# A change to a kernel

A Trainium2 kernel in raw Bass. Each change is traced through the code before it is run; then its result is given, and at the end why.

## The inputs

From the reference program:

~~~python
kernel_name = 'mk_xattn_ffn_d4_seqx_r8_cc85b9'
~~~

The reference program's inputs, by name, type and shape:

~~~text
x: float32 [32, 64, 128]
ctx_1024: float32 [32, 64, 128]
mask_Bx1xSxS2_ik0: int32 [32, 1, 64, 64]
L0_ffn_w1: float32 [512, 128]
L0_ffn_conv_w: float32 [512, 1, 3]
L0_ffn_conv_b: float32 [512]
L0_ffn_w2: float32 [128, 512]
L1_xattn_Wk: float32 [128, 128]
L1_xattn_Wq: float32 [128, 128]
L1_xattn_Wv: float32 [128, 128]
L1_xattn_Wu: float32 [128, 128]
L1_xattn_bu: float32 [128]
L1_ffn_Wg: float32 [128, 8]
L1_ffn_bg: float32 [8]
L1_ffn_W1: float32 [8, 128, 512]
L1_ffn_b1: float32 [8, 512]
L1_ffn_W2: float32 [8, 512, 128]
L1_ffn_b2: float32 [8, 128]
L2_xattn_Wq: float32 [16, 128, 8]
L2_xattn_Wk: float32 [16, 128, 8]
L2_xattn_Wv: float32 [16, 128, 8]
L2_xattn_Wo: float32 [128, 128]
L2_xattn_bo: float32 [128]
L2_ffn_phi: float32 [128, 64, 32]
L2_ffn_W: float32 [64, 128, 128]
L2_ffn_b: float32 [64, 128]
L3_xattn_Wq: float32 [128, 128]
L3_xattn_bq: float32 [128]
L3_xattn_Wk: float32 [128, 128]
L3_xattn_bk: float32 [128]
L3_xattn_Wv: float32 [128, 128]
L3_xattn_bv: float32 [128]
L3_xattn_Wo: float32 [128, 128]
L3_xattn_bo: float32 [128]
L3_ffn_proj_w: float32 [6, 128]
L3_ffn_anchors: float32 [6, 6]
L3_ffn_routing_temp: float32 []
L3_ffn_w1: float32 [6, 128, 64]
L3_ffn_w2: float32 [6, 64, 128]
~~~

## The kernel

This version passes the check below. Parts that the changes do not touch are left out, as marked.

~~~python
from contextlib import ExitStack
import concourse.bass as bass
from concourse import mybir
F32 = mybir.dt.float32
BF16 = mybir.dt.bfloat16
I32 = mybir.dt.int32
ALU = mybir.AluOpType
ACT = mybir.ActivationFunctionType
AX = mybir.AxisListType
B, S, D = 32, 64, 128
N = B * S
T = N // 128
G = 4
TILES = 39
# ... lines 15 to 19 left out
class Step:
    ended = []
    def __init__(self, nc, name):
        self.nc, self.name, self.ctx, self.own = nc, name, ExitStack(), []
# ... lines 24 to 28 left out
    def sb(self, name, shape, dt=F32):
        return self.ctx.enter_context(self.nc.sbuf_tensor(f"{self.name}_{name}", shape, dt))
    def ps(self, name, shape, dt=F32):
        return self.ctx.enter_context(self.nc.psum_tensor(f"{self.name}_{name}", shape, dt))
    def sem(self, name):
        made = self.ctx.enter_context(self.nc.semaphore(f"{self.name}_{name}"))
        self.own.append(made.num)
        return made
    def block(self):
        return self.ctx.enter_context(self.nc.Block())
class Norm:
    def __init__(self, nc, core, st, name, banks, by_quarters=False):
        self.nc, self.core, self.banks, self.by_quarters = nc, core, banks, by_quarters
# ... lines 42 to 54 left out
    def normalise(self, dve, g):
# ... lines 56 to 61 left out
        for t in (4 * g, 4 * g + 1):
            nc.vector.tensor_scalar(xn[:, t, :], x[:, t, :], self.meanvar[:, t, 0:1], self.rstd[:, t:t + 1],
                                    ALU.subtract, ALU.mult).then_inc(self.xn_v, 1)
    def rows(self, g):
        return self.core.l1_xq[:, :, 8 * g:8 * g + 8, :].rearrange("p q b k -> p b q k"), \
            self.banks[g].rearrange("p (b q k) -> p b q k", q=4, k=16)
    def take_v(self, dve, g):
        dve.wait_ge(self.turned_done, g + 1)
        out, own = self.rows(g) if self.by_quarters else (self.core.xnT[:, 512 * g:512 * g + 512], self.banks[g])
        self.nc.vector.tensor_copy(out, own).then_inc(self.xnT_v, 1)
# ... lines 72 to 82 left out
    def take_a(self, act, g):
        act.wait_ge(self.turned_done, g + 1)
        out, own = self.rows(g) if self.by_quarters else (self.core.xnT[:, 512 * g:512 * g + 512], self.banks[g])
        self.nc.scalar.activation(out, own, ACT.Copy).then_inc(self.xnT_a, 1)
# ... lines 87 to 93 left out
class Queries:
    def __init__(self, nc, core, st, w, norm, banks, kT, own_values, values, ring):
        self.nc, self.core, self.w, self.norm, self.banks = nc, core, w, norm, banks
        self.kT, self.own_values, self.values, self.ring = kT, own_values, values, ring
        self.qT = core.xn[:].rearrange("p t d -> p (t d)")
        self.q_made, self.q_taken, self.zeroed = (st.sem(f"{w['name']}_{s}") for s in ("q_made", "q_taken", "zeroed"))
    def ask(self, pe, g):
        self.norm.ready(pe, g)
        self.nc.tensor.matmul(self.banks[g], self.w["Wq"][:], self.core.xnT[:, 512 * g:512 * g + 512], start=True, stop=True).then_inc(self.q_made, 1)
# ... lines 103 to 108 left out
    def lay_apart(self, pool):
        nc, T_, DK = self.nc, T, 8
        apart = self.values.rearrange("p (t m b g d) -> p t m b g d", t=T_, m=8, b=2, g=2)
        nc.gpsimd.memset(self.values, 0.0).then_inc(self.zeroed, 1)
        pool.wait_ge(self.zeroed, 1)
        for g in range(2):
            rows = slice(64 * g, 64 * g + 64)
            own = self.own_values[rows].rearrange("p (t b m d) -> p b t m d", b=2, m=8, d=DK)
# ... lines 117 to 122 stand in the diff
    own = kT[:, 128 * t:128 * t + 128].unsqueeze(1).broadcast_to([128, 8, 128])
    return nc.gpsimd.tensor_tensor(out.rearrange("p (h s) -> p h s", h=8), own, core.head_of[:].unsqueeze(2).broadcast_to([128, 8, 128]), ALU.mult)
def first_norm(nc, core, name):
    x = core.x
    with Step(nc, name) as st:
        norm = Norm(nc, core, st, name, [st.ps(f"turned{i}", [128, 512])[:] for i in range(G)])
# ... lines 129 to 134 left out
        def _(dve):
            dve.wait_ge(core.loaded["x"], 16)
# ... lines 137 to 146 left out
            norm.take_v(dve, 2)
            norm.take_v(dve, 3)
        @block.gpsimd
# ... lines 150 to 156 stand in the diff
            norm.begin()
            for g in range(G):
                norm.deviate(act, g)
# ... lines 160 to 165 left out
        def _(pe):
            pe.wait_ge(core.loaded["consts"], core.consts_count)
            for g in range(G):
                norm.turn(pe, g)
def warp(nc, core):
    ctxT, xnT, R = core.ctxT, core.xnT, 16
    W = S + 1
    costs_dram = nc.dram_tensor("costs", [B, S, S], F32, kind="Internal").ap()
    with Step(nc, "warp") as st:
# ... lines 175 to 184 left out
        seen = st.sb("seen", [128, S])
# ... lines 186 to 237 left out
        def _(pool):
# ... lines 239 to 245 left out
            pool.wait_ge(core.loaded["bias"], 16)
            nc.gpsimd.tensor_copy(core.bias_parts[:], core.conv_bias[:]).then_inc(part_step, 1)
            pool.wait_ge(part_step, 1)
            nc.gpsimd.tensor_tensor(rest[:, 0, :], core.conv_bias[:], core.bias_parts[:], ALU.subtract).then_inc(part_step, 1)
# ... lines 250 to 252 left out
            nc.gpsimd.tensor_tensor(rest[:, 1, :], rest[:, 0, :], parts[:, 0, :], ALU.subtract).then_inc(part_step, 1)
# ... lines 254 to 261 left out
            pool.wait_ge(core.loaded["biases"], 16)
# ... lines 263 to 265 left out
            nc.gpsimd.tensor_tensor(core.biases[:], core.biases[:], core.bias16[:], ALU.subtract).then_inc(split_step, 1)
# ... lines 267 to 270 left out
            nc.gpsimd.tensor_tensor(core.biases[low], core.biases[low], core.bias16[low], ALU.subtract).then_inc(split_step, 1)
# ... lines 272 to 274 left out
        def _(act):
            for k in range(2):
                half = slice(1024 * k, 1024 * k + 1024)
                nc.scalar.activation(xsq[:, half], xnT[:, half], ACT.Square).then_inc(xsq_done, 1)
# ... lines 279 to 284 left out
            nc.scalar.activation(cq.rearrange("p q b k -> p b q k"), ctxT[:].rearrange("p (b q k) -> p b q k", q=4, k=16),
                                 ACT.Copy).then_inc(cq_done, 1)
            act.wait_ge(core.loaded["l1"], core.l1["loads"])
            for g in range(G):
                act.wait_ge(part_done, 2 * g + 1)
                nc.scalar.activation(core.l1_asked[:, g, :, 1], by_head(dist_ps[0]), ACT.Copy).then_inc(v_read, 1)
# ... lines 291 to 294 left out
                nc.scalar.activation(by_head_keys[:, g], by_head(dist_ps[1]), ACT.Copy).then_inc(k_read, 1)
            act.wait_ge(values_set, 1)
            for g in range(G):
                act.wait_ge(keys_turned, g + 1)
                for i in range(2):
                    rows = slice(64 * i, 64 * i + 64)
# ... lines 301 to 303 left out
            for n, w in enumerate((core.l3, core.l2)):
                act.wait_ge(core.loaded[w["name"]], w["loads"])
                if n:
                    act.wait_ge(kept_out, 16)
                for c in range(8):
                    act.wait_ge(early_made, 8 * n + c + 1)
                    nc.scalar.activation(core.early[:, 512 * c:512 * c + 512], moved[2 + c % 2][:].rearrange("p k d -> p (k d)"),
                                         ACT.Identity, bias=(w["bk"] if c < G else core.zero)[:, 0:1]).then_inc(early_taken, 1)
            act.wait_ge(bias_made, 1)
            nc.scalar.activation(core.biases[:, 2, :], last_bias, ACT.Copy).then_inc(bias_taken, 1)
        @block.tensor
        def _(pe):
# ... lines 316 to 333 left out
            pe.wait_ge(core.loaded["taps"], 16)
# ... lines 335 to 337 left out
            pe.wait_ge(core.loaded["l1"], core.l1["loads"])
# ... lines 339 to 355 left out
            for n, w in enumerate((core.l3, core.l2)):
                pe.wait_ge(core.loaded[w["name"]], w["loads"])
                of_parity = w["Wv"][:].rearrange("p (m g d) -> p g m d", g=2, d=8)
                for c in range(8):
# ... lines 360 to 364 left out
                    else:
                        for b in range(8):
                            own = ctxT[:, 512 * (c - G) + S * b:512 * (c - G) + S * b + S]
# ... lines 368 to 385 left out
            for g in range(G):
                for k in range(4):
# ... lines 388 to 390 left out
                    for h in range(2):
                        half = slice(S * h, S * h + S)
# ... lines 393 to 396 left out
        def _(dve):
# ... lines 398 to 405 left out
            for k in range(2):
                half = slice(8 * k, 8 * k + 8)
# ... lines 408 to 433 left out
            for i in range(S):
                q, r = divmod(i, R)
                P = quarter(q)
# ... lines 437 to 466 left out
            for k in range(S):
                q, r = divmod(S - 1 - k, R)
                P = quarter(q)
# ... lines 470 to 487 left out
            for g in range(G):
                dve.wait_ge(moved_done, g + 1)
                for h in range(2):
                    half = slice(S * h, S * h + S)
                    xs = core.x[half, 4 * g:4 * g + 4, :]
                    nc.vector.tensor_tensor(xs, moved[2 * (g % 2) + h][half], xs, ALU.add).then_inc(added, 1)
def bit_ffn(nc, core):
    H, C = 512, 4
    x, xn = core.x, core.xn
    with Step(nc, "bit") as st:
# ... lines 498 to 511 left out
        step = st.sb("step", [128, T])
# ... lines 513 to 518 left out
        up = [st.ps(f"up{i}", [128, H]) for i in range(3)]
# ... lines 520 to 526 left out
        up_done, h_done = st.sem("up_done"), st.sem("h_done")
        peak_done, step_done, per_done = st.sem("peak_done"), st.sem("step_done"), st.sem("per_done")
        raised_done, whole_done, scale_done = st.sem("raised_done"), st.sem("whole_done"), st.sem("scale_done")
# ... lines 530 to 550 left out
        def _(pe):
# ... lines 552 to 558 left out
            def raise_tile(t):
# ... lines 560 to 569 left out
                last.then_inc(up_done, 1)
# ... lines 571 to 614 left out
        def _(act):
# ... lines 616 to 623 left out
            def take_in(g):
                act.wait_ge(turned_done, g + 1)
                mine = slice(8 * g, 8 * g + 8)
                nc.scalar.activation(inT[:, 1, mine, :], turned[:], ACT.Copy).then_inc(inT_done, 1)
                nc.scalar.activation(inT[:, 0, mine, 1:S], turned[:, :, 0:S - 1], ACT.Copy).then_inc(inT_done, 1)
                nc.scalar.activation(inT[:, 2, mine, 0:S - 1], turned[:, :, 1:S], ACT.Copy).then_inc(inT_done, 1)
            def bend(t):
                act.wait_ge(up_done, t + 1)
                if t >= 3:
                    act.wait_ge(raised_done, t - 2)
                nc.scalar.activation(h[t % 3][:], up[t % 3][:], ACT.Silu).then_inc(h_done, 1)
            def take_out(t):
# ... lines 636 to 638 left out
                nc.scalar.activation(wholeT[t % 2][:], wholeT_ps[t % 2][:], ACT.Copy).then_inc(wholeT_taken, 1)
# ... lines 640 to 671 left out
        def _(dve):
# ... lines 673 to 705 left out
            def measure(t):
                dve.wait_ge(h_done, t + 1)
                own = slice(t, t + 1)
                nc.vector.tensor_reduce(peak[:, own], h[t % 3][:], AX.X, ALU.max, apply_absolute_value=True).then_inc(peak_done, 1)
                dve.wait_ge(peak_done, t + 1)
                nc.vector.tensor_scalar(step[:, own], peak[:, own], EPS, 1.0 / 127.0, ALU.max, ALU.mult).then_inc(step_done, 1)
                dve.wait_ge(step_done, t + 1)
                nc.vector.reciprocal(per[:, own], step[:, own]).then_inc(per_done, 1)
                nc.vector.tensor_scalar_mul(scale[:, own], step[:, own], core.bit_mean[:, 1:2]).then_inc(scale_done, 1)
# ... lines 715 to 717 left out
                nc.vector.tensor_scalar(raised[t % 2][:], h[t % 3][:], per[:, own], ROUND, ALU.mult, ALU.add).then_inc(raised_done, 1)
                dve.wait_ge(raised_done, t + 1)
# ... lines 720 to 764 left out
            norm.normalise(dve, 3)
            norm.take_v(dve, 3)
            for g in (1, 3):
# ... lines 768 to 774 stand in the diff
    with Step(nc, name) as st:
        under = [st.sb(f"under{p}", [128, 16]) for p in range(2)]
        shifted = [st.sb(f"shifted{p}", [128, KEEP, S]) for p in range(2)]
# ... lines 778 to 782 left out
        scores = [st.ps(f"score{p}", S16) for p in range(2)]
        turned = [st.ps(f"turned{j}", [128, 4, 128]) for j in range(2)]
        mix = st.ps("mix", [128, 512])
        out = st.ps("out", [128, 512])
# ... lines 787 to 793 left out
        both = [bank[:].rearrange("p n s -> p (n s)") for bank in scores]
# ... lines 795 to 798 left out
        def _(sp):
            for dst, source, sem in loads:
                sp.dma_start(dst, source).then_inc(sem, 16)
        @block.gpsimd
        def _(pool):
            def spread_keys(t):
                if t >= 4:
                    pool.wait_ge(score_done, t - 3)
                spread(keys[t % 4], t).then_inc(keys_done, 1)
            def share(t):
                pool.wait_ge(inv_done, t + 1)
                nc.gpsimd.tensor_tensor(prob[t % 4][:], prob[t % 4][:], inv[t % 2][:].unsqueeze(2).broadcast_to(S16),
                                        ALU.mult).then_inc(share_done, 1)
            for t in range(prepared, 3):
                spread_keys(t)
# ... lines 814 to 819 stand in the diff
        def _(pe):
            def score_tile(t):
                if t >= prepared:
# ... lines 823 to 845 left out
            def put_out(t):
# ... lines 847 to 849 left out
                output(out, mixedT[t % 2]).then_inc(out_done, 1)
# ... lines 851 to 865 left out
            for g in range(G):
                if g == 2:
                    norm.turn(pe, 3)
                if read:
                    norm.ready(pe, g)
                    read(pe, g, mix).then_inc(read_done, 1)
        @block.scalar
        def _(act):
# ... lines 874 to 889 left out
            def take_turned(t, j, ready, done):
# ... lines 891 to 893 left out
                nc.scalar.activation(probT[t % 2][:, 4 * j:4 * j + 4, :], turned[j][:], ACT.Copy).then_inc(done, 1)
# ... lines 895 to 922 left out
        def _(dve):
# ... lines 924 to 928 left out
            def shift(t):
                dve.wait_ge(top_done, t + 1)
                nc.vector.tensor_tensor(shifted[t % 2][:], scores[t % 2][:, 0:KEEP, :],
                                        under[t % 2][:, 0:KEEP].unsqueeze(2).broadcast_to([128, KEEP, S]), ALU.add).then_inc(shifted_done, 1)
# ... lines 933 to 983 left out
def spread_sets(nc, core, out, t):
    return nc.gpsimd.tensor_tensor(out, core.l1_keys[:, t // 4].rearrange("p j h d q -> p (j h d q)"),
                                   core.tile_of[:, t % 4:t % 4 + 1].broadcast_to([128, 16 * S]), ALU.mult)
def l1_attention(nc, core, loads):
    H = 8
    wu, asked, values = core.l1["Wu"], core.l1_asked, core.l1_values
    normed = (core.xn[:].rearrange("p t d -> p (t d)"), core.xnT[:])
    ring = [normed[p // 2][:, 1024 * (p % 2):1024 * (p % 2) + 1024] for p in range(4)]
    def score(out, own, t):
        own = own.rearrange("p (j h s) -> p h j s", j=2, h=H)
        for h in range(H):
            last = nc.tensor.matmul(out[:, 2 * h:2 * h + 2, :], asked[:, t // 4, h].rearrange("p a d q -> p (a d q)"),
                                    own[:, h], start=True, stop=True)
        return last
    def output(out, mixedT):
# ... lines 999 to 1003 left out
    def route_group(pe, g, bank):
        if g == 0:
            pe.wait_ge(core.loaded["gate"], 32)
        for t in range(4 * g, 4 * g + 4):
            last = nc.tensor.matmul(bank[:, 8 * t:8 * t + 8], core.xnT[:, 128 * t:128 * t + 128], core.Wg[:], start=True, stop=True)
        return last
# ... lines 1010 to 1017 stand in the diff
    equal = st.sb("equal", [128, T, E])
    rank = st.sb("rank", [128, T])
    pick = [st.sb(f"pick{i}", [128, T, E]) for i in range(2)]
    rest = st.sb("rest", [128, T, E])
    step = st.sem("choose_step")
    n = 0
    wide = lambda v: v.unsqueeze(2).broadcast_to([128, T, E])
    for i, src in enumerate((logits, rest)):
        nc.vector.tensor_reduce(top[:, i, :], src[:], AX.X, ALU.max).then_inc(step, 1)
        dve.wait_ge(step, n + 1)
        nc.vector.tensor_tensor(equal[:], src[:], wide(top[:, i, :]), ALU.is_equal).then_inc(step, 1)
# ... lines 1029 to 1033 left out
        nc.vector.tensor_tensor(pick[i][:], equal[:], wide(rank[:]), ALU.is_equal).then_inc(step, 1)
# ... lines 1035 to 1041 left out
    nc.vector.tensor_tensor(share[:, 0], top[:, 1], top[:, 0], ALU.subtract).then_inc(act_exp[0], 1)
# ... lines 1043 to 1054 left out
def moe_storage(nc, core):
    E, F, C, a = 8, 512, 4, core.a
    life = core.moe_life = ExitStack()
    room = lambda name, shape, dt=F32: life.enter_context(nc.sbuf_tensor(f"moe_{name}", shape, dt))
    core.moe_w1, core.moe_w2 = room("w1", [128, E, F]), room("w2", [128, E, C * D])
    core.sums = room("sums", [128, 2, 128], BF16)
    core.count, core.block_no, core.lane, core.spare_row = room("count", [128, 128]), room("block_no", [128, 2 * T]), room("lane", [128, 1]), room("spare_row", [128, TILES])
    core.moe_in = life.enter_context(nc.semaphore("moe_in"))
# ... lines 1063 to 1065 left out
def moe(nc, core):
    E, F, C, M = 8, 512, 4, 2 * T
    a, x, xn, xnT = core.a, core.x, core.xn, core.xnT
    rows_dram = nc.dram_tensor("moe_rows", [N, D], F32, kind="Internal").ap()
    back_dram = nc.dram_tensor("moe_back", [2 * N + 128 * TILES, D], F32, kind="Internal").ap()
# ... lines 1071 to 1077 stand in the diff
        share = st.sb("share", [128, 4, T])
        tiles, ends, starts, one = st.sb("tiles", [128, E]), st.sb("ends", [128, E]), st.sb("starts", [128, E]), st.sb("one", [128, E])
        number, numbers, place = st.sb("number", [128, T, E]), st.sb("numbers", [128, 2, T, E]), st.sb("place", [128, M])
        tile_of, lane_of = st.sb("tile_no", [128, M]), st.sb("lane_no", [128, M])
        past, of_tile, expert = st.sb("past", [1, TILES, E]), st.sb("of_tile", [1, TILES]), st.sb("expert_no", [1, TILES], I32)
        tables = core.l1_values[:].rearrange("p b q i k -> p (b q i k)").bitcast(BF16)
        lanes = tables[:, 0:128 * M].rearrange("p (m s) -> p m s", m=M)
        rows = tables[:, 128 * M:128 * M + 2 * TILES * M].rearrange("p (m v j) -> p m v j", m=M, v=2)
        equals = st.sb("equals", [128, M, TILES], BF16)
        held, second, spare = st.sb("held", [128, TILES]), st.sb("second", [128, TILES]), st.sb("spare", [128, TILES])
        source, target = st.sb("source", [128, TILES], I32), st.sb("target", [128, TILES], I32)
        taken = [xn[:, r, :] for r in range(RING)]
        takenT = [st.sb(f"takenT{r}", [128, 128]) for r in range(2)]
        rings = st.sb("rings", [128, 8, F])
        raised, hidden = [rings[:, r, :] for r in range(3)], [rings[:, 3 + r, :] for r in range(3)]
        hiddenT = [rings[:, 6 + r, :].rearrange("p (c s) -> p c s", c=C) for r in range(2)]
        given = [xnT[:, 128 * r:128 * r + 128] for r in range(RING)]
        b2 = st.sb("b2", [128, E, D])
        down = [st.ps(f"down{r}", [128, 512]) for r in range(2)]
        up = [st.ps(f"up{r}", [128, F]) for r in range(2)]
        turned = [st.ps(f"turned{r}", [128, C, 128]) for r in range(2)]
        step, lows_done, equal_done = st.sem("step"), st.sem("lows_done"), st.sem("equal_done")
# ... lines 1100 to 1102 left out
        gathered, scattered = core.gathered, core.scattered
        takenT_made, takenT_done, up_done = st.sem("takenT_made"), st.sem("takenT_done"), st.sem("up_done")
        raised_done, hidden_done = st.sem("raised_done"), st.sem("hidden_done")
        turned_done, hiddenT_done = st.sem("turned_done"), st.sem("hiddenT_done")
# ... lines 1107 to 1113 stand in the diff
        core.l2_values, core.l2_ring = values, [ring[:, 1024 * n:1024 * n + 1024] for n in range(4)]
        core.l2_queries = queries = Queries(nc, core, st, core.l2, norm, [bank[:] for bank in moved + down], core.early[:, 0:N],
                                            core.early[:, N:2 * N], values, core.l2_ring)
# ... lines 1117 to 1121 left out
        def bring_back(queue, k):
            for r in range(RING):
                queue.wait_ge(scattered[r], 16 * len(range(r, TILES, RING)))
# ... lines 1125 to 1136 left out
        def _(pool):
            def gather(i):
                if i >= RING:
                    pool.wait_ge(takenT_made, i - RING + 1)
                nc.gpsimd.indirect_dma_start(taken[i % RING], None, rows_dram, bass.IndirectOffsetOnAxis(source[:, i:i + 1], 0)).then_inc(gathered[i % RING], 16)
            def scatter(i):
# ... lines 1143 to 1152 stand in the diff
                gather(i)
            for i in range(TILES):
# ... lines 1155 to 1166 stand in the diff
                pe.wait_ge(gathered[i % RING], 16 * (i // RING + 1))
                if i >= 2:
                    pe.wait_ge(takenT_done, i - 1)
                nc.tensor.transpose(moved[i % 2][:, 0:128], taken[i % RING], core.ident[:]).then_inc(takenT_made, 1)
            def raise_tile(i):
                pe.wait_ge(takenT_done, i + 1)
                if i >= 2:
                    pe.wait_ge(raised_done, i - 1)
                nc.tensor.matmul(up[i % 2][:], takenT[i % 2][:], core.moe_w1[:, bass.ds(experts[i], 1), :].rearrange("p e f -> p (e f)"),
                                 start=True, stop=True).then_inc(up_done, 1)
            def turn_hidden(i):
                pe.wait_ge(hidden_done, i + 1)
# ... lines 1179 to 1209 left out
            def learn(number):
                own = slice(len(experts), len(experts) + number)
# ... lines 1212 to 1229 left out
            pe.wait_ge(core.loaded["l2"], core.l2["loads"])
            pe.wait_ge(raised_done, TILES)
            norm.turn(pe, 0)
            norm.turn(pe, 1)
            pe.wait_ge(hiddenT_done, TILES)
            norm.turn(pe, 2)
            pe.wait_ge(takenT_done, TILES)
            pe.wait_ge(given_done, TILES)
# ... lines 1238 to 1243 left out
        def _(act):
# ... lines 1245 to 1251 left out
            def bend(i):
                act.wait_ge(raised_done, i + 1)
                if i >= 3:
                    act.wait_ge(turned_done, i - 2)
                nc.scalar.activation(hidden[i % 3], raised[i % 3], ACT.Silu).then_inc(hidden_done, 1)
            def take_hidden(i):
# ... lines 1258 to 1260 left out
                nc.scalar.activation(hiddenT[i % 2], turned[i % 2][:], ACT.Copy).then_inc(hiddenT_done, 1)
            for i in range(TILES + 2):
                if there(i - 2):
                    take_hidden(i - 2)
# ... lines 1265 to 1270 stand in the diff
                act.wait_ge(back_in[0][g], 16)
                for t in range(4 * g, 4 * g + 4):
                    last = nc.scalar.activation(back[:, 0, t, :], back[:, 0, t, :], ACT.Copy, scale=share[:, 3, t:t + 1])
# ... lines 1274 to 1291 left out
        def _(dve):
# ... lines 1293 to 1300 left out
            dve.wait_ge(core.loaded["first8"], 16)
# ... lines 1302 to 1312 left out
            nc.vector.tensor_tensor(share[:, 0], top[:, 1], top[:, 0], ALU.subtract).then_inc(gap_done, 1)
# ... lines 1314 to 1327 left out
            for q in range(4):
                own = slice(8 * q, 8 * q + 8)
                nc.vector.tensor_tensor(equals[:, own, :], core.count[:, 0:TILES].unsqueeze(1).broadcast_to([128, 8, TILES]),
                                        tile_of[:, own].unsqueeze(2).broadcast_to([128, 8, TILES]), ALU.is_equal).then_inc(equal_done, 1)
# ... lines 1332 to 1358 left out
            def take_rows(i):
                dve.wait_ge(takenT_made, i + 1)
                if i >= 2:
                    dve.wait_ge(up_done, i - 1)
                nc.vector.tensor_copy(takenT[i % 2][:], moved[i % 2][:, 0:128]).then_inc(takenT_done, 1)
            def bias(i):
                dve.wait_ge(up_done, i + 1)
                if i >= 3:
                    dve.wait_ge(hidden_done, i - 2)
                nc.vector.tensor_tensor(raised[i % 3], up[i % 2][:], b1[:, bass.ds(experts[i], 1), :].rearrange("p e f -> p (e f)"),
                                        ALU.add).then_inc(raised_done, 1)
            def give(i):
                dve.wait_ge(down_done, i + 1)
                if i >= RING:
                    dve.wait_ge(scattered[i % RING], 16 * (i // RING))
# ... lines 1374 to 1377 left out
            for i in range(TILES + 3):
                if there(i + 1):
                    take_rows(i + 1)
                if there(i):
                    bias(i)
                if there(i - 3):
                    give(i - 3)
                if there(i + 3):
                    learn(i + 3)
                if i == 2:
                    dve.wait_ge(exp_done, 1)
                    done(nc.vector.tensor_scalar_add(share[:, 2], share[:, 1], 1.0))
# ... lines 1390 to 1395 stand in the diff
                    last = nc.vector.scalar_tensor_tensor(x[:, t, :], back[:, 1, t, :], share[:, 2, t:t + 1], x[:, t, :], ALU.mult, ALU.add)
                last.then_inc(added, 1)
                dve.wait_ge(added, g + 1)
                dve.wait_ge(weighed, g + 1)
                nc.vector.tensor_tensor(x[:, 4 * g:4 * g + 4, :], x[:, 4 * g:4 * g + 4, :], back[:, 0, 4 * g:4 * g + 4, :],
                                        ALU.add).then_inc(x_done, 1)
                dve.wait_ge(x_done, g + 1)
# ... lines 1403 to 1412 left out
def head_attention(nc, core, name, w, masked, queries, next_norm, **read):
    qT, values = queries.qT, queries.values.rearrange("p (t m w) -> p t m w", t=T, m=8)
    def score(out, keys, t):
        keys = keys.rearrange("p (a b s) -> p a b s", a=8, b=2)
        for r in range(2):
            rows = slice(64 * r, 64 * r + 64)
            for b in range(2):
                own = qT[rows, 128 * t + 64 * b:128 * t + 64 * b + 64]
                last = nc.tensor.matmul(out[64 * b:64 * b + 64, 8 * r:8 * r + 8, :], own, keys[rows, :, b, :],
                                        start=True, stop=not masked)
        if masked:
            hidden = core.mask_bias[:, S * t:S * t + S].unsqueeze(1).broadcast_to([128, 8, S])
            for r in range(2):
                last = nc.tensor.matmul(out[:, 8 * r:8 * r + 8, :], core.ident16[:], hidden, start=False, stop=True)
        return last
    def output(out, mixedT):
        for i in range(2):
            for b in range(2):
                nc.tensor.matmul(out[64 * b:64 * b + 64, 0:128], mixedT[:, i, 64 * b:64 * b + 64], w["Wo"][:, b, i, :],
# ... lines 1432 to 1438 stand in the diff
    E = 6
    def code_group(pe, g, bank):
        if g == 0:
            pe.wait_ge(core.loaded["code"], core.code_loads)
        for t in range(4 * g, 4 * g + 4):
            last = nc.tensor.matmul(bank[:, E * t:E * t + E], core.xnT[:, 128 * t:128 * t + 128], core.code_w[:], start=True, stop=True)
        return last
    def take_codes(act, bank):
        nc.scalar.activation(core.code[:], bank[:, 0:T * E].rearrange("p (t e) -> p t e", e=E), ACT.Tanh, scale=1.0 / 0.3)
    head_attention(nc, core, "l3", core.l3, False, core.l3_queries, "ln7", read=code_group, on_act=take_codes)
def soft_moe(nc, core):
    a = core.a
    I, SC, P4 = 8, 256, 4
    with Step(nc, "soft") as st:
# ... lines 1453 to 1455 left out
        spread = [core.l3_ring[:].rearrange("p (t s) -> p t s", t=T), st.sb("spread1", [128, T, SC])]
# ... lines 1457 to 1468 left out
        own = st.sb("own", [128, I, T])
# ... lines 1470 to 1496 left out
        core.l3_queries = queries = Queries(nc, core, st, core.l3, norm, [flat(swap_ps), flat4(expert_ps[0]), flat4(expert_ps[1]), flat(mix_ps)],
                                            kept[:, 0:N], kept[:, N:2 * N], core.l3_values[:], [core.l3_ring[:, 1024 * n:1024 * n + 1024] for n in range(4)])
# ... lines 1499 to 1511 left out
        def _(pe):
            def logits(j, k):
# ... lines 1514 to 1543 left out
            def fill_slots(i, g):
# ... lines 1545 to 1550 left out
                for tt in range(2):
                    t = 2 * g + tt
                    for h in range(2):
                        rows = slice(64 * h, 64 * h + 64)
# ... lines 1555 to 1584 left out
            pe.wait_ge(core.loaded["phi"], 16)
            pe.wait_ge(core.loaded["halves"], 16)
# ... lines 1587 to 1750 left out
        def _(dve):
            def survey(j, k):
                dve.wait_ge(logit_taken, 8 * j + k + 1)
                here = spread[j % 2][:, 2 * k:2 * k + 2, :]
                nc.vector.tensor_reduce(own[:, j, 2 * k:2 * k + 2], here, AX.X, ALU.max, negate=True).then_inc(own_done, 1)
                if k == 1:
                    if j:
                        dve.wait_ge(tall_done, j)
                    nc.vector.tensor_tensor(high[:], spread[j % 2][:, 0:2, :], here, ALU.max).then_inc(high_step, 1)
# ... lines 1760 to 1762 left out
            def conclude(j):
# ... lines 1764 to 1768 left out
                if j:
                    nc.vector.tensor_tensor(neg[:, j, :], neg[:, j - 1, :], own[:, j, :], ALU.min).then_inc(neg_done, 1)
                    dve.wait_ge(neg_done, j + 1)
                    nc.vector.tensor_tensor(gap[:, j, :], neg[:, j, :], neg[:, j - 1, :], ALU.subtract).then_inc(gap_done, 1)
                else:
                    nc.vector.tensor_copy(neg[:, 0, :], own[:, 0, :]).then_inc(neg_done, 1)
# ... lines 1775 to 1779 left out
            def lower_first(k):
                dve.wait_ge(peak_done, 1)
                dve.wait_ge(comb_done, k + 1)
                nc.vector.tensor_tensor(spread[0][:, quarter(k), :], spread[0][:, quarter(k), :], wide(peak),
                                        ALU.subtract).then_inc(low_done, 1)
# ... lines 1785 to 1933 left out
            norm.take_v(dve, 2)
            norm.normalise(dve, 3)
            norm.take_v(dve, 3)
# ... lines 1937 to 1952 stand in the diff
        gap_done, exp_done, route_done = st.sem("gap_done"), st.sem("exp_done"), st.sem("route_done")
        up_done, hidden_done, scaled_done = st.sem("up_done"), st.sem("hidden_done"), st.sem("scaled_done")
        turned_done, hiddenT_done = st.sem("turned_done"), st.sem("hiddenT_done")
# ... lines 1956 to 1962 left out
                sp.dma_start(core.a["out"].rearrange("(t h) s d -> (h s) t d", h=2)[:, 4 * g:4 * g + 4, :],
                             x[:, 4 * g:4 * g + 4, :]).then_inc(stored, 16)
            sp.wait_ge(stored, 16 * G)
# ... lines 1966 to 1974 stand in the diff
                    pe.wait_ge(hiddenT_done, t - 1)
                for c in range(P):
                    last = nc.tensor.transpose(turned[t % 2][:, c, :], hidden[:, t, 2 * c:2 * c + 2, :].rearrange("p e h -> p (e h)"), core.ident[:])
                last.then_inc(turned_done, 1)
            def lower_tile(t):
# ... lines 1980 to 1983 left out
                for c in range(P):
                    last = nc.tensor.matmul(down[g % 2][:, k, :], hiddenT[t % 2][:, c, :], core.code_w2[:, c, :], start=(c == 0), stop=(c == P - 1))
                last.then_inc(down_done, 1)
            for i in range(T + AHEAD + 1):
                if there(i):
                    raise_tile(i)
                if there(i - AHEAD):
                    turn_tile(i - AHEAD)
                if there(i - AHEAD - 1):
                    lower_tile(i - AHEAD - 1)
        @block.vector
        def _(dve):
# ... lines 1996 to 2010 stand in the diff
            dve.wait_ge(route_done, 1)
            def scale(t):
                dve.wait_ge(hidden_done, t + 1)
                nc.vector.tensor_tensor(hidden[:, t], hidden[:, t], core.code_route[:, t, :].unsqueeze(2).broadcast_to([128, E, HID]),
# ... lines 2015 to 2021 left out
                    add(t // 4 - 1)
            add(G - 1)
        @block.scalar
# ... lines 2025 to 2044 stand in the diff
    load("ways", core.columns[:], a["columns"])
    load("ways", core.batch_of[:], a["batch_of"])
    core.bit_mean = sb("bit_mean", [128, 2])
    core.tap_w = sb("tap_w", [128, 3, 512])
    core.bit_w2 = sb("bit_w2", [128, 512], BF16)
    core.bias_parts = sb("bias_parts", [65, 512], BF16)
    core.ones16 = sb("ones16", [65, 128], BF16)
    core.bias16 = sb("bias16", [65, 3, D], BF16)
    core.Wg, core.bg = sb("Wg", [128, 8]), sb("bg", [128, 8])
    core.first8, core.gates = sb("first8", [128, 8]), sb("gates", [128, T, 8])
# ... lines 2055 to 2076 left out
    core.head_of = sb("head_of", [128, 8])
    load("head_of", core.head_of[:], a["head_of"])
    core.mask = sb("mask", [128, T, S], I32)
    core.mask_bias = sb("mask_bias", [128, T * S], BF16)
# ... lines 2081 to 2085 left out
    core.parity, core.tile_of = sb("parity", [128, 2]), sb("tile_of", [128, 4])
    load("l1", core.parity[:], a["parity"])
    load("l1", core.tile_of[:], a["tile_of"])
    core.l1_xq = core.xnT[:].rearrange("p (q b k) -> p q b k", q=4, k=16)
    core.code_loads = 16 * 6
    core.code_w, core.code_temp = sb("code_w", [128, 6]), sb("code_temp", [128, 1])
    core.code_w1, core.code_w2 = sb("code_w1", [128, 384]), sb("code_w2", [128, 3, D])
    core.anchors, core.first6 = sb("anchors", [128, 6, 6]), sb("first6", [128, 6])
    core.code_route, core.code = sb("code_route", [128, T, 6]), sb("code", [128, T, 6])
# ... lines 2095 to 2098 left out
    core.halves = sb("halves", [128, 128])
    core.phi = sb("phi", [128, 16, 128])
    load("halves", core.halves[:], a["halves"])
    load("phi", core.phi[:], a["soft_phi"].rearrange("c d s -> d c s"))
def layout(v):
# ... lines 2104 to 2109 left out
    batch, half = np.arange(128)[:, None, None] % B, np.arange(2)[:, None]
# ... lines 2111 to 2139 left out
    for key in ("l2", "l3"):
        apart = np.zeros((4, 2, 2, 8, 2, 2, D), np.float32)
# ... lines 2142 to 2169 left out
    for at, sem in enumerate(done):
# ... lines 2171 to 2173 left out
def build(nc, a):
    core = Core()
    with ExitStack() as life:
        def sb(name, shape, dt=F32):
            return life.enter_context(nc.sbuf_tensor(name, shape, dt))
        core.x = sb("x_tok", [128, T, D])
        core.xflat = core.x[:].rearrange("p t d -> p (t d)")
        core.xn = sb("xn_tok", [128, T, D])
        core.xnT = sb("xnT", [128, N])
        core.ctxT = sb("ctxT", [128, N])
        core.ident = sb("ident", [128, 128])
        core.ones = sb("ones", [128, 128])
        core.eps = sb("eps", [128, 1])
        core.gathered = [life.enter_context(nc.semaphore(f"gathered{r}")) for r in range(8)]
        core.scattered = [life.enter_context(nc.semaphore(f"scattered{r}")) for r in range(8)]
        core.a = a
        core.loaded = {}
        loads = []
        def load(name, dst, src):
            if name not in core.loaded:
                core.loaded[name] = life.enter_context(nc.semaphore(f"loaded_{name}"))
# ... lines 2195 to 2199 left out
        core.ident16 = sb("ident16", [128, 128], BF16)
        loads.append((core.ident16[:], a["ident16"], core.loaded["consts"]))
        core.zero = sb("zero", [128, 1])
        loads.append((core.zero[:], a["zero"], core.loaded["consts"]))
        core.consts_count = 80
        load("ctxT", core.ctxT[:], a["ctxT"])
        prepare(nc, core, sb, load)
        core.kept_life, core.l1_life = ExitStack(), ExitStack()
        core.l1_asked = core.kept_life.enter_context(nc.sbuf_tensor("l1_asked", [128, G, 8, 2, 16, 4], F32))
        core.kept_in = life.enter_context(nc.semaphore("kept_in"))
        core.kept_dram = nc.dram_tensor("kept", [128, 2 * N], F32, kind="Internal").ap()
        core.early = core.l1_life.enter_context(nc.sbuf_tensor("early", [128, 2 * N], F32))
        core.l1_keys = core.l1_life.enter_context(nc.sbuf_tensor("l1_keys", [128, G, 2, 8, 16, 4], F32))
        core.l1_values = core.l1_life.enter_context(nc.sbuf_tensor("l1_values", [128, B, 4, 2, 16], F32))
        early = sum(sem in [core.loaded[n] for n in ("x", "consts", "ctxT", "ways")] for dst, src, sem in loads)
        core.first_loads, core.late = loads[:early], loads[early:]
# ... lines 2216 to 2229 left out
            with (nc.sbuf_tensor("ctx_square", [128, N], F32) as core.ctx_square,
                  nc.sbuf_tensor("less_half", [128, S], F32) as core.less_half):
                first_norm(nc, core, "ln0")
                warp(nc, core)
        Step.ended.extend(core.loaded[n].num for n in ("ctx", "bit", "taps", "bias", "biases"))
        bit_ffn(nc, core)
        loads = moe_storage(nc, core)
# ... lines 2237 to 2261 left out
~~~

## The check

Each version is built for the chip and then run in the instruction-level simulator with its race detector on. The run must end, and the outputs must be finite and agree with the reference within bounds. A version can fail by a data race, a semaphore race, a deadlock, NaN or inf, wrong values, a read of memory that it has not written, or a refusal by the build. The simulator fills memory that was never written with NaN and refuses most reads of bytes that still belong to an earlier tile.

## Change 1, to the kernel above

~~~diff
--- before.py
+++ after.py
@@ -117,6 +117,14 @@
             for b in range(2):
                 nc.gpsimd.tensor_copy(apart[rows, :, :, b, g, :], own[:, b]).then_inc(self.zeroed, 1)
         pool.wait_ge(self.zeroed, 5)
+    def clear(self, engine):
+        engine.memset(self.values, 0.0).then_inc(self.zeroed, 1)
+    def lay(self, g, copy):
+        apart = self.values.rearrange("p (t m b g d) -> p t m b g d", t=T, m=8, b=2, g=2)
+        rows = slice(64 * g, 64 * g + 64)
+        own = self.own_values[rows].rearrange("p (t b m d) -> p b t m d", b=2, m=8, d=8)
+        for b in range(2):
+            copy(apart[rows, :, :, b, g, :], own[:, b]).then_inc(self.zeroed, 1)
     def spread(self, t):
         return spread_heads(self.nc, self.core, self.kT, self.ring[t % 4], t)
 def spread_heads(nc, core, kT, out, t):
@@ -150,7 +158,9 @@
         def _(pool):
             nc.gpsimd.memset(core.less_half[:], -0.5)
             pool.wait_ge(core.loaded["ctxT"], 16)
-            nc.gpsimd.tensor_tensor(core.ctx_square[:], core.ctxT[:], core.ctxT[:], ALU.mult)
+            for q in range(4):
+                own = slice(512 * q, 512 * q + 512)
+                nc.gpsimd.tensor_tensor(core.ctx_square[:, own], core.ctxT[:, own], core.ctxT[:, own], ALU.mult)
         @block.scalar
         def _(act):
             act.wait_ge(core.loaded["consts"], core.consts_count)
@@ -768,7 +778,7 @@
                 dve.wait_ge(asked_done, g + 1)
                 nc.vector.tensor_copy(core.l1_asked[:, g, :, 0], by_head(norm.banks[g]))
 def attend(nc, core, name, score, value, output, mix_scale, spread, keys, prepared, next_norm, sets=1, loads=(), read=None,
-           on_act=None, on_dve=None):
+           on_act=None, on_dve=None, beside=None):
     KEEP = 12
     R, S16 = range(T + 5), [128, 16, S]
     there = lambda t: 0 <= t < T
@@ -814,6 +824,8 @@
             for i in R:
                 if there(i + 3) and i + 3 >= prepared:
                     spread_keys(i + 3)
+                if beside:
+                    beside(pool, i)
                 if there(i - 1):
                     share(i - 1)
         @block.tensor
@@ -1010,8 +1022,15 @@
     def take_gates(dve, bank):
         nc.vector.tensor_tensor(core.gates[:], bank[:, 0:8 * T].rearrange("p (t e) -> p t e", e=8),
                                 core.bg[:].unsqueeze(1).broadcast_to([128, T, 8]), ALU.add)
+    def hide(pool, i):
+        if i == 1:
+            pool.wait_ge(core.loaded["mask"], 16)
+        if 1 <= i <= 4:
+            own = slice(4 * i - 4, 4 * i)
+            nc.gpsimd.tensor_scalar(core.mask_bias[:].rearrange("p (t s) -> p t s", s=S)[:, own], core.mask[:, own, :], 0.0, -1e20,
+                                    ALU.is_equal, ALU.mult)
     attend(nc, core, "l1", score, lambda t, m: values[:, 2 * t + m // 4, m % 4].rearrange("p i k -> p (i k)"),
-           output, 0.5, lambda out, t: spread_sets(nc, core, out, t), ring, 2, "ln3", 2, loads, route_group, on_dve=take_gates)
+           output, 0.5, lambda out, t: spread_sets(nc, core, out, t), ring, 2, "ln3", 2, loads, route_group, on_dve=take_gates, beside=hide)
 def choose_two(nc, st, dve, act_exp, done, logits, first, weights, E):
     K = T * E
     top = st.sb("top", [128, 2, T])
@@ -1071,7 +1090,6 @@
     there, RING = lambda i: 0 <= i < TILES, 8
     with Step(nc, "expert") as st:
         moved = [st.ps(f"moved{r}", [128, 512]) for r in range(2)]
-        zero, zero_done = st.sb("zero", [128, T * S]), st.sem("zero_done")
         gates, equal, rest = core.gates, st.sb("equal", [128, T, E]), st.sb("rest", [128, T, E])
         top, best = st.sb("top", [128, 2, T]), st.sb("best", [128, T])
         pick, either = st.sb("pick", [128, 2, T, E]), st.sb("either", [128, T, E], BF16)
@@ -1107,7 +1125,7 @@
         down_done, given_done = st.sem("down_done"), st.sem("given_done")
         back_in = [[st.sem(f"back_in{k}{g}") for g in range(G)] for k in range(2)]
         added, weighed, shares_done = st.sem("added"), st.sem("weighed"), st.sem("shares_done")
-        x_done = st.sem("x_done")
+        x_done, first_keys = st.sem("x_done"), st.sem("first_keys")
         flat = lambda bank: bank[:].rearrange("p c s -> p (c s)")
         norm = Norm(nc, core, st, "ln4", [up[0][:], up[1][:], flat(turned[0]), flat(turned[1])])
         values, ring = core.l1_keys[:].rearrange("p g j h k q -> p (g j h k q)"), core.l1_values[:].rearrange("p b q i k -> p (b q i k)")
@@ -1143,10 +1161,6 @@
                 pool.wait_ge(given_done, i + 1)
                 nc.gpsimd.indirect_dma_start(back_dram, bass.IndirectOffsetOnAxis(target[:, i:i + 1], 0), given[i % RING], None).then_inc(scattered[i % RING], 16)
             clear_released(nc, pool)
-            pool.wait_ge(core.loaded["mask"], 16)
-            nc.gpsimd.tensor_copy(zero[:], core.mask[:].rearrange("p t s -> p (t s)")).then_inc(zero_done, 1)
-            pool.wait_ge(zero_done, 1)
-            nc.gpsimd.tensor_scalar(core.mask_bias[:], zero[:], 0.0, -1e20, ALU.is_equal, ALU.mult)
             pool.wait_ge(stored, 16 * G)
             pool.wait_ge(index_done, 2)
             for i in range(RING):
@@ -1155,12 +1169,11 @@
                 scatter(i)
                 if there(i + RING):
                     gather(i + RING)
-            pool.wait_ge(raised_done, TILES)
-            for r in range(RING):
-                pool.wait_ge(scattered[r], 16 * len(range(r, TILES, RING)))
-            queries.lay_apart(pool)
-            for t in range(4):
-                queries.spread(t)
+            queries.spread(0).then_inc(first_keys, 1)
+            pool.wait_ge(first_keys, 1)
+            pool.wait_ge(queries.zeroed, 1)
+            queries.lay(1, nc.gpsimd.tensor_copy)
+            pool.wait_ge(queries.zeroed, 5)
         @block.tensor
         def _(pe):
             def turn_taken(i):
@@ -1265,6 +1278,8 @@
                 if there(i):
                     bend(i)
             bring_back(act, 0)
+            act.wait_ge(queries.zeroed, 1)
+            queries.lay(0, lambda out, own: nc.scalar.activation(out, own, ACT.Copy))
             norm.begin()
             act.wait_ge(shares_done, 1)
             def weigh(g):
@@ -1390,6 +1405,8 @@
                     done(nc.vector.reciprocal(share[:, 3], share[:, 2]))
                     nc.vector.tensor_tensor(share[:, 2], share[:, 1], share[:, 3], ALU.mult).then_inc(shares_done, 1)
                     dve.wait_ge(shares_done, 1)
+            dve.wait_ge(raised_done, TILES)
+            queries.clear(nc.vector)
             for g in range(G):
                 dve.wait_ge(back_in[1][g], 16)
                 for t in range(4 * g, 4 * g + 4):
@@ -1432,7 +1449,7 @@
                                  start=(i == 0), stop=False)
         return nc.tensor.matmul(out[:, 0:128], core.ones16[:], core.bias16[:, 1 if masked else 2, :], start=False, stop=True)
     attend(nc, core, name, score, lambda t, m: values[:, t, m], output, 1.0,
-           lambda out, t: spread_heads(nc, core, queries.kT, out, t), queries.ring, 4, next_norm, **read)
+           lambda out, t: spread_heads(nc, core, queries.kT, out, t), queries.ring, 1 if masked else 4, next_norm, **read)
 def l2_attention(nc, core):
     head_attention(nc, core, "l2", core.l2, True, core.l2_queries, "ln5")
 def l3_attention(nc, core):
@@ -1937,16 +1954,16 @@
             queries.take_v(dve, 1)
             queries.take_v(dve, 3)
 def code_moe(nc, core):
-    E, HID, K, P, AHEAD = 6, 64, 6, 3, 8
+    E, HID, K, P, AHEAD = 6, 64, 6, 3, 12
     x, xnT = core.x, core.xnT
     there = lambda t: 0 <= t < T
     with Step(nc, "codex") as st:
         code, dot, logits = core.code, st.sb("dot", [128, T, E]), st.sb("logits", [128, T, E])
         both = st.sb("both", [128, T, E, K])
-        temp = st.sb("temp", [128, 2])
+        temp, half = st.sb("temp", [128, 2]), st.sb("half", [128, 1])
         hidden = st.sb("hidden", [128, T, E, HID])
         hiddenT = [st.sb(f"hiddenT{i}", [128, P, 128]) for i in range(2)]
-        up = [st.ps(f"up{i}", [128, 512]) for i in range(3)]
+        up = [st.ps(f"up{i}", [128, 512]) for i in range(4)]
         turned = [st.ps(f"turned{i}", [128, 4, 128]) for i in range(2)]
         down = [st.ps(f"down{i}", [128, 4, D]) for i in range(2)]
         step = st.sem("step")
@@ -1966,9 +1983,9 @@
         @block.tensor
         def _(pe):
             def raise_tile(t):
-                if t >= 3:
-                    pe.wait_ge(hidden_done, t - 2)
-                nc.tensor.matmul(up[t % 3][:, 0:E * HID], xnT[:, 128 * t:128 * t + 128], core.code_w1[:], start=True, stop=True).then_inc(up_done, 1)
+                if t >= 4:
+                    pe.wait_ge(hidden_done, t - 3)
+                nc.tensor.matmul(up[t % 4][:, 0:E * HID], xnT[:, 128 * t:128 * t + 128], core.code_w1[:], start=True, stop=True).then_inc(up_done, 1)
             def turn_tile(t):
                 pe.wait_ge(scaled_done, t + 1)
                 if t >= 2:
@@ -1996,15 +2013,14 @@
             nc.vector.tensor_scalar_max(temp[:, 0:1], core.code_temp[:], 0.1).then_inc(step, 1)
             dve.wait_ge(step, 1)
             nc.vector.reciprocal(temp[:, 1:2], temp[:, 0:1]).then_inc(step, 1)
-            for e in range(E):
-                last = nc.vector.tensor_tensor(both[:, :, e, :], code[:], core.anchors[:, e, :].unsqueeze(1).broadcast_to([128, T, K]), ALU.mult)
-            last.then_inc(step, 1)
+            nc.vector.tensor_tensor(both[:], code[:].unsqueeze(2).broadcast_to([128, T, E, K]),
+                                    core.anchors[:].unsqueeze(1).broadcast_to([128, T, E, K]), ALU.mult).then_inc(step, 1)
+            dve.wait_ge(step, 2)
+            nc.vector.tensor_scalar_mul(half[:], temp[:, 1:2], 0.5).then_inc(step, 1)
             dve.wait_ge(step, 3)
             nc.vector.tensor_reduce(dot[:], both[:], AX.X, ALU.add).then_inc(step, 1)
-            dve.wait_ge(step, 4)
-            nc.vector.tensor_scalar(logits[:], dot[:], 6.0, 0.5, ALU.subtract, ALU.mult).then_inc(step, 1)
             dve.wait_ge(step, 5)
-            nc.vector.tensor_scalar_mul(logits[:], logits[:], temp[:, 1:2]).then_inc(step, 1)
+            nc.vector.tensor_scalar(logits[:], dot[:], 6.0, half[:, 0:1], ALU.subtract, ALU.mult).then_inc(step, 1)
             dve.wait_ge(step, 6)
             first = core.first6[:].unsqueeze(1).broadcast_to([128, T, E])
             share.append(choose_two(nc, st, dve, (gap_done, exp_done), route_done, logits, first, core.code_route[:], E))
@@ -2025,20 +2041,21 @@
         def _(act):
             def bend(t):
                 act.wait_ge(up_done, t + 1)
-                nc.scalar.activation(hidden[:, t].rearrange("p e h -> p (e h)"), up[t % 3][:, 0:E * HID], ACT.Gelu_apprx_tanh).then_inc(hidden_done, 1)
+                nc.scalar.activation(hidden[:, t].rearrange("p e h -> p (e h)"), up[t % 4][:, 0:E * HID], ACT.Gelu_apprx_tanh).then_inc(hidden_done, 1)
             def take(t):
                 act.wait_ge(turned_done, t + 1)
                 if t >= 2:
                     act.wait_ge(down_done, t - 1)
                 nc.scalar.activation(hiddenT[t % 2][:], turned[t % 2][:, 0:P, :], ACT.Copy).then_inc(hiddenT_done, 1)
-            for t in range(AHEAD):
+            for t in range(8):
                 bend(t)
             act.wait_ge(gap_done, 1)
             nc.scalar.activation(share[0][:, 1], share[0][:, 0], ACT.Exp).then_inc(exp_done, 1)
-            for i in range(AHEAD, T + AHEAD):
+            for i in range(8, T + 10):
                 if there(i):
                     bend(i)
-                take(i - AHEAD)
+                if there(i - 10):
+                    take(i - 10)
 def prepare(nc, core, sb, load):
     a = core.a
     core.columns, core.batch_of = sb("columns", [128, S]), sb("batch_of", [128, 2, T])
~~~

### Trace

1. Hunks in order.
- `Queries` gains `clear` (memset of `self.values`, one `zeroed` increment) and `lay(g, copy)` (two copies, two increments).
- `ln0`: the Pool square of `ctxT` becomes four 512-column pieces.
- `attend` gains `beside`, called on Pool in each trip. `l1_attention` passes `hide`, which writes `mask_bias` from the int32 `mask`.
- `moe`: `zero`, `zero_done` and the mask lines go; `first_keys` is added; Pool's `lay_apart` and four spreads become `spread(0)` and `lay(1)`; ACT does `lay(0)`; DVE does `clear`.
- `head_attention`: `prepared` is 1 for l2 and 4 for l3.
- `code_moe`: AHEAD 12, a fourth `up` bank, `half`, one 4-D product, new `step` counts, and ACT takes at lag 10.

2. `ctx_square`. The slices 0:512, 512:1024, 1024:1536 and 1536:2048 cover all N=2048 columns once. No piece reads another's output, and no semaphore was attached before. The bytes and values are the same.

3. `hide` indices. R runs 0..20. i=1 takes tiles 0:4, i=2 4:8, i=3 8:12 and i=4 12:16, so all 16 are written. The output view is [64 cols] x 4 tiles, and `core.mask[:, own, :]` is [128,4,64]. The input is int32 in SBUF and the output bf16 in SBUF, with Pool touching no PSUM. Is the direct int32 read equal to the old copy through fp32? The Trainium skill says the ordinary elementwise path on GPSIMD computes in fp32, so a mask of 0 compares equal to 0.0 and yields -1e20, and any other value yields 0. The old `zero` copy did the same conversion separately.

4. Is `mask` in memory by l1? `pool.wait_ge(core.loaded["mask"], 16)` guards the read at i=1, and Pool's queue carries it to i=2..4. The issue of the load is in lines left out. If it were queued only in the expert step, this wait would hang. The printed code has `core.late` loads that warp already waits on (l1, l2, l3), and attend's SP issues its own `loads` without waiting on Pool. Nothing printed places mask later. The old wait stood after `clear_released`, so the semaphore was not among those cleared there. The reader is l2's PE, several blocks later.

5. `clear` on DVE. `values` views `l1_keys`, 4096 words, and the rearrange 16*8*2*2*8 = 4096 fits. Who may still read these bytes? The old guard was `raised_done, TILES`, and b1 is 8*512 = 4096 words, a likely tenant whose definition is left out. DVE now waits `raised_done, TILES` itself, and its loop has also run `give(38)`, which waits `down_done` 39. The old Pool memset ran before any wait on the `back` consumers, so `back` cannot lie there. The move adds no reader in flight.

6. The removed Pool waits on `scattered`. Pool's last `scatter(38)` waited `given_done` 39, so all expert compute precedes `spread(0)`. Pending scatters read `given` (in `xnT`) and `target`. `spread(0)` writes `ring[0]`, words 0..1023 of `l1_values`, and reads `early[:, 0:N]` and `head_of`, which are disjoint from those. `ring[0]` overlays half of `lanes` (the table is 128*32 bf16 = 2048 words). Its use belongs to the index work, and Pool waited `index_done` 2 before gathering. Completion of the scatters is still awaited by `bring_back` on each calling queue before any read of `back_dram`, and DVE overwrites `xnT` only after `back_in`.

7. `zeroed`. DVE's memset makes it 1. ACT waits 1, then adds 2; Pool waits 1, then adds 2; Pool waits 5. Could the wait for 1 be met by something else? Every copy's increment sits behind a wait for 1, so the first increment is always the memset's. The wait for 5 needs all of them, as 1+2+2 = 5. Two engines add concurrently, but no wait lies at 2, 3 or 4, so no wait depends on which came first.

8. Do the two `lay` halves collide? ACT writes rows 0:64 with g=0 and Pool rows 64:128 with g=1, so their partitions are disjoint. Output and input are both [64,16,8,8], three free dims. ACT starts at partition 0 and Pool at 64. The `lambda` returns the activation, so `.then_inc` has an instruction. `spread` returns `spread_heads`' instruction, so `.then_inc(first_keys, 1)` works, and Pool waits on it.

9. Cycle among ACT, DVE and SP in the expert step? ACT reaches `wait zeroed 1` after its 41 trips and `bring_back`. DVE reaches `clear` after its loop, whose only printed ACT needs are `hidden_done` and `exp_done`, both earlier in ACT's stream. After `clear`, DVE waits `back_in[1]` from the other queue and then `weighed`, which ACT raises after `lay`. The chain runs one way.

10. l2 with prepared=1. Pool spreads 1 and 2 first, then i=0 gives 3, i=1 gives 4 (after `score_done` 1), up to i=12 giving 15. That is 15 increments for tiles 1..15. The count PE waits for is in a left-out line after `if t >= prepared:`; l1 uses 2 and l3 uses 4 through the same parameter. Ring slots 1..3 are written before their scores and slot 0 came from the expert block. `kT` is already read in l2 for t≥4, so it is alive.

11. `code_moe` PSUM. 4 `up` + 2 `turned` + 2 `down`, each 2 KiB per partition, make exactly 8 banks. `raise_tile(4)` waits `hidden_done` 1, which is `bend(0)` reading `up[0]`. `raise_tile(15)` waits 12, which is `bend(11)` on bank 3. `bend` uses the same t%4.

12. Order of PE and ACT. PE trip 12 is raise 12 (needs `hidden_done` 9) then turn 0. ACT trip 10 is bend 10 then take 0, with bends 0..8 long done. PE 13: raise 13 (needs 10), turn 1, lower 0 (after take 0). ACT 11: bend 11, take 1. PE 14: raise 14 (needs 11), turn 2 (needs `hiddenT_done` 1), lower 1. ACT 12: bend 12, take 2, needing `down_done` 1, raised in PE 13. PE 15 needs `hidden_done` 12, and bend 11 precedes take 1. At the end, ACT trip 25 does take 15 with turn 15 at PE trip 27 and lower 13 at PE trip 26; lower 15 is trip 28, the last of range(29). DVE's `scale(15)` needs bend 15, behind take 4, behind turn 4 and `scale(4)`, which is earlier. `add(0)` needs lower 3, placed after turn 4, and comes no earlier than `scale(4)`. No cycle appears.

13. `step` counts: max 1, reciprocal 2, product 3, `half` 4, reduce 5, logits 6. `wait 2` before `half` covers `temp[:,1:2]`; VectorE is strict FIFO, so the product cannot supply the second increment first. `wait 3` covers `both`. `wait 5` covers `half` and `dot`, including the pointer scalar, which the Trainium skill warns is read stale without a wait. Logits are (dot-6)*(0.5/temp), as before.

14. Product operands: `code` has free dims [6,16],[0,6],[1,6]; anchors are [0,16],[6,6],[1,6]. The Trainium skill describes tensor_tensor as three 3-D patterns, and partitions come separately, so three free dims fit. both[t,e,k] = code[t,k]*anchors[e,k] matches the old loop.

15. Weighing. No fault was met. The remaining doubts are the unseen mask load and any unseen user of `zero`. The riskiest new access is the DVE memset over `l1_keys`, closed by `dve.wait_ge(raised_done, TILES)`, with the split copies closed by the waits for 1 and 5. The forecast is that the version passes.

Verdict before the run: it passes the check (chance of passing: 84 in 100).

### Result

The version failed with a data race.

~~~text
RaceCondition: Serialization hazard (Pool instruction with Q7 core 4 reading SBUF partitions 64-79 then Pool instruction with Q7 core 0 reading SBUF partitions 64-79): the earlier instruction completes at semaphore $108 >= 80 and engine Pool has only waited for $108 >= 64 when the current instruction issues; two Q7 cores both reading, or both writing, the same 16 SBUF partitions at the same time can corrupt data and hang the Pool engine (seen on trn2 hardware). Make the Pool engine wait for the earlier instruction's completion before it issues the current one.
Earlier instruction:
I-3875 :  PL DMACopy out=[dt.float32@moe_back_set:[[128, 9088], [1, 128]]] in=[dt.float32@xnT_set:[[2048, 128], [1, 128]], dt.int32@expert_target_set+32:[[39, 128], [1, 1]], R[Pool_last_index_3873]] queue=qPoolDynamic mode=Copy oob_is_err=True cce_op=AluOpType.bypass single_packet=False ant_dge_precooked=False  update:S[scattered0]+=16
Current instruction:
I-3903 :  PL TensorCopy wait:S[expert_l2_zeroed]>=1 out=[dt.float32@l1_keys_set+262152:[[4096, 64], [32, 128], [1, 8]]] in=[dt.float32@early_set+264192:[[4096, 64], [128, 16], [1, 64]]]  update:S[expert_l2_zeroed]++1
~~~

## Trying a fix

The earlier instruction, I-3875, is `scatter(32)`: `target` column 32, ring slot 0. Slot 0 carries tiles 0, 8, 16, 24 and 32, so it completes at `scattered[0]` = 80. Pool knows only 64, through `give(32)` and `given_done`. The current instruction, I-3903, is the first copy of `queries.lay(1, nc.gpsimd.tensor_copy)`. Its operands start at partition 64, so core 0 reads partitions 64-79, which core 4 may still be reading for the scatter. The change removed Pool's `scattered` waits, which had covered `lay_apart`; step 6 weighed bytes alone. A repair must order the scatters before that copy, or keep each core on its own partitions. Restoring the waits would do; exchanging the halves keeps the change's shorter Pool wait. `lay_apart` is unchanged; the new `hide` and `spread` operands start at partition 0.

~~~diff
--- before.py
+++ after.py
@@ -1173,5 +1173,5 @@
             pool.wait_ge(first_keys, 1)
             pool.wait_ge(queries.zeroed, 1)
-            queries.lay(1, nc.gpsimd.tensor_copy)
+            queries.lay(0, nc.gpsimd.tensor_copy)
             pool.wait_ge(queries.zeroed, 5)
         @block.tensor
@@ -1280,5 +1280,5 @@
             bring_back(act, 0)
             act.wait_ge(queries.zeroed, 1)
-            queries.lay(0, lambda out, own: nc.scalar.activation(out, own, ACT.Copy))
+            queries.lay(1, lambda out, own: nc.scalar.activation(out, own, ACT.Copy))
             norm.begin()
             act.wait_ge(shares_done, 1)
~~~

Pool's copies now start at partition 0, so cores 0-3 read and write partitions 0-63, each core on the same partitions as in the scatters. ACT takes partitions 64-127 after `bring_back`, and has no Q7 cores. The halves remain disjoint and the `zeroed` total remains 1+2+2 = 5; no storage is added. Pool's wait for 5 also inherits ACT's waits on all scatters. The main risk is a later fault hidden by this stop, in l2 or `code_moe`. Chance of passing: 85 in 100.

The patched version passed the check.

The run confirms that the exchange removes the reported hazard; the patched version was not run on a chip. It cures the fault: Pool's copies now keep each core on its own partitions, without a wait added before them. Of what the change set out to do it alters only which engine lays which half. "Pool knows only 64, through `give(32)` and `given_done`" rests partly on left-out lines, since the increment of `given_done` is not printed.

## Why change 1 failed

The message's core numbers show the deciding rule: in a Pool compute instruction the Q7 cores are counted from the operand's start partition, and the clash goes by partitions, so disjoint tensors do not help. Before the change, Pool waited for full `scattered` counts ahead of `lay_apart`, whose copies with g = 1 also started at partition 64. By the message the hazard is real on trn2, with corrupt data or a Pool hang possible.

The trace in hindsight. Step 6 went wrong. It examined the removed `scattered` waits only for bytes: `given`, `target`, `back_dram` and `ring[0]`. It then closed on "Completion of the scatters is still awaited by `bring_back` on each calling queue", but Pool learns of ACT's waits only at its wait for 5, after its copies.

Step 8 noted "Pool rows 64:128" and "Pool at 64", yet compared that copy only with ACT's half, not with its Pool predecessors. The printed `rows = slice(64 * g, 64 * g + 64)` with g = 1, set beside scatters 31 to 38 and no Pool wait for their completion, pointed to the clash. The `first_keys` wait orders `spread(0)` before the copy, but says nothing of the DMAs.

Step 15 repeated the error: it called the split copies "closed by the waits for 1 and 5". The wait for 1 does not cover the last scatters, and the wait for 5 comes too late.

To carry over. When a change removes Pool's waits on its own earlier instructions, indirect DMAs included, compare which Q7 core takes which partitions in them and in the Pool instructions that follow. A compute operand with another start partition shifts the cores. Where two different cores would then both read, or both write, the same 16 partitions, either Pool must first have waited for the earlier instruction's completion, by a wait or an explicit drain, even where the tensors differ, or the work must be divided so that each core keeps its own partitions.
